# A change to a kernel

A Trainium2 kernel in Tile for eight cores. Each change is traced through the code before it is run; then its result is given, and at the end why.

## The inputs

From the reference program:

~~~python
kernel_name = 'mk_cond_resid_d1_seqx_r4_d36b50'
def setup_float32(seed: int=0):
    np.random.seed(seed)
    _w = jnp.asarray
    def _rec_inputs():
        import jax
        import jax.numpy as jnp
        _rk = jax.random.key(0)
        x = -0.0005207 + 1.001 * jax.random.normal(jax.random.fold_in(_rk, 1), (8, 512, 256), jnp.float32)
        _lenS = 512 - jax.random.randint(jax.random.fold_in(_rk, 7), (8,), 0, max(1, 512 // 4) + 1, jnp.int32)
        _lenS2 = 512 - jax.random.randint(jax.random.fold_in(_rk, 8), (8,), 0, max(1, 512 // 4) + 1, jnp.int32)
        fside_Bx8_0 = jax.random.uniform(jax.random.fold_in(_rk, 11), (8, 8), jnp.float32, 0.0, 0.556406)
        condB_sharedgateprob = jax.random.uniform(jax.random.fold_in(_rk, 12), (8,), jnp.float32, 0.0, 0.794948)
        return (x, fside_Bx8_0, condB_sharedgateprob)
    x, fside_Bx8_0, condB_sharedgateprob = _rec_inputs()
    def _L0_cond_setup():
        import jax, jax.numpy as jnp
        import numpy as np
        E, B, S, D, F = (8, 2, 256, 256, 1024)
        key = jax.random.key(0)
        ks = jax.random.split(key, 9)
        sc_d = 1.0 / np.sqrt(D)
        sc_f = 1.0 / np.sqrt(F)
        hidden_states = jax.random.normal(ks[0], (B, S, D), dtype=jnp.float32)
        gating_probs = jax.nn.softmax(jax.random.normal(ks[1], (B, E), dtype=jnp.float32), axis=-1)
        shared_gate_prob = jax.nn.sigmoid(jax.random.normal(ks[2], (B, 1), dtype=jnp.float32))
        Wg = jax.random.normal(ks[3], (E, D, F), dtype=jnp.float32) * sc_d
        Wu = jax.random.normal(ks[4], (E, D, F), dtype=jnp.float32) * sc_d
        Wd = jax.random.normal(ks[5], (E, F, D), dtype=jnp.float32) * sc_f
        Sg = jax.random.normal(ks[6], (D, F), dtype=jnp.float32) * sc_d
        Su = jax.random.normal(ks[7], (D, F), dtype=jnp.float32) * sc_d
        Sd = jax.random.normal(ks[8], (F, D), dtype=jnp.float32) * sc_f
        return {'hidden_states': hidden_states, 'gating_probs': gating_probs, 'shared_gate_prob': shared_gate_prob, 'Wg': Wg, 'Wu': Wu, 'Wd': Wd, 'Sg': Sg, 'Su': Su, 'Sd': Sd}
    _L0_cond_all = _L0_cond_setup()
    _L0_cond_in = {k: v for k, v in _L0_cond_all.items() if k in ('Wg', 'Wu', 'Wd', 'Sg', 'Su', 'Sd')}
    del _L0_cond_all
    return {'x': x, 'fside_Bx8_0': fside_Bx8_0, 'condB_sharedgateprob': condB_sharedgateprob, 'L0_cond_Wg': _L0_cond_in['Wg'], 'L0_cond_Wu': _L0_cond_in['Wu'], 'L0_cond_Wd': _L0_cond_in['Wd'], 'L0_cond_Sg': _L0_cond_in['Sg'], 'L0_cond_Su': _L0_cond_in['Su'], 'L0_cond_Sd': _L0_cond_in['Sd']}
def setup_inputs():
    return {k: jnp.asarray(v).astype(jnp.bfloat16) for k, v in setup_float32(0).items()}
~~~

## The kernel

This version passes the check below.

~~~python
from concourse import bass, mybir
from concourse.libnrt import PhysicalAddress, get_dma_mask_from_physical, logical_to_physical_core_id
from concourse.masks import make_identity
BF = mybir.dt.bfloat16
F32 = mybir.dt.float32
ACT = mybir.ActivationFunctionType
ALU = mybir.AluOpType
PE = mybir.EngineType.PE
POOL = mybir.EngineType.Pool
SP = mybir.EngineType.SP
AX = ("core_a", "core_b", "hbm")
NE = 9
NDEFER = 3
N_WARM = 8
def input_shard_spec():
    return {
        "x": (AX, None, None),
        "fside_Bx8_0": (AX, None),
        "condB_sharedgateprob": (AX,),
    }
def kernel(tc, ins, outs):
    nc = tc.nc
    x = ins["x"]
    Wg, Wu, Wd = ins["L0_cond_Wg"], ins["L0_cond_Wu"], ins["L0_cond_Wd"]
    Sg, Su, Sd = ins["L0_cond_Sg"], ins["L0_cond_Su"], ins["L0_cond_Sd"]
    out = outs[0]
    with (
        tc.sbuf_pool(name="const", bufs=1) as cpool,
        tc.sbuf_pool(name="wts", bufs=1) as wpool,
        tc.sbuf_pool(name="work", bufs=4) as work,
        tc.sbuf_pool(name="hp", bufs=8 * NDEFER + 5) as hp,
        tc.psum_pool(name="ps_o", bufs=1) as ps_o,
        tc.psum_pool(name="ps_gu", bufs=3) as ps_gu,
    ):
        warm = cpool.tile([128, 256], BF, name="warm")
        nc.vector.memset(warm[:], 0.5)
        x_sb = cpool.tile([128, 4, 256], BF, name="x_sb")
        for hf in range(2):
            nc.sync.dma_start(out=x_sb[:, 2 * hf:2 * hf + 2, :],
                              in_=x[0, hf * 256:(hf + 1) * 256, :].rearrange("(c p) d -> p c d", p=128))
        ident = cpool.tile([128, 128], BF, name="ident")
        make_identity(nc, ident[:])
        tbl = cpool.tile([128, 1], BF, name="tbl")
        nc.scalar.activation(tbl[:], warm[:, 0:1], ACT.Silu)
        gb = cpool.tile([128, 9], BF, name="gb")
        wg, wu, wd = [], [], []
        for e in range(NE):
            g_src = (Wg[e] if e < 8 else Sg[:, :]).rearrange("(k p) f -> p k f", p=128)
            u_src = (Wu[e] if e < 8 else Su[:, :]).rearrange("(k p) f -> p k f", p=128)
            d_src = (Wd[e] if e < 8 else Sd[:, :]).rearrange("(c p) d -> p c d", p=128)
            cuts = [(0, 2), (2, 4), (4, 8)] if e == 0 else [(0, 8)]
            gm, um, dm = {}, {}, {}
            for lo, hi in cuts:
                tg = wpool.tile([128, 2, (hi - lo) * 128], BF, name=f"wg{e}_{lo}")
                tu = wpool.tile([128, 2, (hi - lo) * 128], BF, name=f"wu{e}_{lo}")
                td = wpool.tile([128, hi - lo, 256], BF, name=f"wd{e}_{lo}")
                nc.sync.dma_start(out=tg[:], in_=g_src[:, :, lo * 128:hi * 128])
                nc.sync.dma_start(out=tu[:], in_=u_src[:, :, lo * 128:hi * 128])
                if e == 0 and lo == 0:
                    nc.sync.dma_start(out=gb[:, 0:8], in_=ins["fside_Bx8_0"][:, :].to_broadcast([128, 8]))
                    nc.sync.dma_start(out=gb[:, 8:9], in_=ins["condB_sharedgateprob"][:].unsqueeze(1).to_broadcast([128, 1]))
                nc.sync.dma_start(out=td[:], in_=d_src[:, lo:hi, :])
                for c in range(lo, hi):
                    gm[c] = (tg, (c - lo) * 128)
                    um[c] = (tu, (c - lo) * 128)
                    dm[c] = (td, c - lo)
            wg.append(gm)
            wu.append(um)
            wd.append(dm)
        coef = cpool.tile([128, 9], F32, name="coef")
        om = cpool.tile([128, 1], F32, name="om")
        nc.gpsimd.tensor_copy(out=coef[:, 8:9], in_=gb[:, 8:9])
        nc.gpsimd.tensor_scalar(out=om[:], in0=gb[:, 8:9], scalar1=-1.0, scalar2=1.0, op0=ALU.mult, op1=ALU.add)
        nc.gpsimd.tensor_scalar(out=coef[:, 0:8], in0=gb[:, 0:8], scalar1=om[:, 0:1], scalar2=None, op0=ALU.mult)
        mine = [cpool.tile([128, 256], BF, name=f"mine{s}") for s in range(4)]
        every = [cpool.tile([128, 8, 256], BF, name=f"every{s}") for s in range(4)]
        xT = [cpool.tile([128, 512], BF, name=f"xT{k}") for k in range(2)]
        po = [ps_o.tile([128, 2, 256], F32, name=f"po{i}") for i in range(2)]
        def down(e, c, h, s, first, last):
            nc.tensor.matmul(po[s % 2][:, s // 2, :], lhsT=h[:, s * 128:(s + 1) * 128], rhs=wd[e][c][0][:, wd[e][c][1], :],
                             start=first and s < 2, stop=last, skip_group_check=True)
        with (
            tc.manual_schedule(engines={PE}),
            tc.collective(replica_groups=[list(range(8))], shared_outs=[t[:] for t in every], sems=4) as cc,
        ):
            pw = ps_gu.tile([128, 256], F32, name="pw", tag="u")
            for i in range(N_WARM):
                nc.tensor.matmul(pw[:], lhsT=warm[:, 0:128], rhs=warm[:], start=True, stop=True)
            for hf in range(2):
                for k in range(2):
                    pt = ps_gu.tile([128, 256], BF, name="pt", tag="g" if k == 0 else "u")
                    for c in range(2):
                        nc.tensor.transpose(pt[:, c * 128:(c + 1) * 128], x_sb[:, 2 * hf + c, k * 128:(k + 1) * 128], ident[:])
                    (nc.vector.tensor_copy if k == 0 else nc.scalar.copy)(out=xT[k][:, hf * 256:(hf + 1) * 256], in_=pt[:])
            def gate_up(p, w, c, halves):
                t, o = w[c]
                for i in range(halves):
                    n = 512 // halves
                    for k in range(2):
                        nc.tensor.matmul(p[:, i * n:(i + 1) * n], lhsT=t[:, k, o:o + 128], rhs=xT[k][:, i * n:(i + 1) * n],
                                         start=k == 0 and i == 0, stop=k == 1 and i == halves - 1, skip_group_check=halves > 1)
            pend = []
            hs = []
            n = 0
            for e in range(NE):
                for c in range(8):
                    pg = ps_gu.tile([128, 512], F32, name="pg", tag="g")
                    pu = ps_gu.tile([128, 512], F32, name="pu", tag="u")
                    gate_up(pg, wg[e], c, 2 if e == 0 and c == 0 else 1)
                    gate_up(pu, wu[e], c, 1)
                    sg = work.tile([128, 512], BF, name="sg")
                    nc.scalar.activation(sg[:], pg[:], ACT.Silu)
                    h = hp.tile([128, 512], BF, name="h")
                    nc.vector.scalar_tensor_tensor(out=h[:], in0=pu[:], scalar=coef[:, e:e + 1], in1=sg[:], op0=ALU.mult, op1=ALU.mult)
                    if e >= NE - NDEFER:
                        hs.append((e, c, h))
                    else:
                        pend.append((e, c, h))
                    if len(pend) > 2 or (e >= NE - NDEFER and pend):
                        pe_, pc_, ph_ = pend.pop(0)
                        for s in range(4):
                            down(pe_, pc_, ph_, s, first=n == 0, last=False)
                        n += 1
            for s in range(4):
                for i, (e, c, h) in enumerate(hs):
                    down(e, c, h, s, first=False, last=i == len(hs) - 1)
                nc.vector.tensor_tensor(out=mine[s][:], in0=po[s % 2][:, s // 2, :], in1=x_sb[:, s, :], op=ALU.add)
            for arm in tc.SwitchCoreId([POOL, SP]):
                rank = arm.logical % 8
                base = arm.logical - rank
                phys = [logical_to_physical_core_id(base + r, arm.node_id_4) for r in range(8)]
                dst = PhysicalAddress.from_phys(phys[0], node_id=arm.node_id_4)
                masks = [get_dma_mask_from_physical(phys[r], phys[0]) for r in range(8)]
                if rank == 0:
                    cc.wait_entry_barrier(synchronizes=[every[0][:]])
                    total = sum(bin(m).count("1") for m in masks[1:])
                    for s in range(4):
                        nc.sync.dma_start(out=out[0, s * 128:(s + 1) * 128, :], in_=mine[s][:])
                        cc.wait_inc(cc.sems[s], total, acquire=[every[s][:]])
                        nc.sync.dma_start(out=out[1:8, s * 128:(s + 1) * 128, :].rearrange("b p d -> p b d"), in_=every[s][:, 1:8, :])
                else:
                    for s in range(4):
                        cc.remote_dma(every[s][:, rank, :], mine[s][:], remote_sem=cc.sems[s],
                                      pid=dst.pnc, routing_id=dst.rid, dma_engine_mask=masks[rank])
~~~

## The check

Each version is built for the chip and then run in the instruction-level simulator with its race detector on. The run must end, and the outputs must be finite and agree with the reference within bounds. A version can fail by a data race, a semaphore race, a deadlock, NaN or inf, wrong values, a read of memory that it has not written, or a refusal by the build. The simulator fills memory that was never written with NaN and refuses most reads of bytes that still belong to an earlier tile. Tile gives a tile its slot at its first write; tiles of one tag take their slots in the order in which the code first writes them, while other ready work may be reordered; a deadlock over slots is found when the kernel is built.

## Change 1, to the kernel above

~~~diff
--- before.py
+++ after.py
@@ -10,7 +10,10 @@
 SP = mybir.EngineType.SP
 AX = ("core_a", "core_b", "hbm")
 NE = 9
-NDEFER = 3
+PLAIN0 = 2
+PLAIN1 = 12
+RESERVE = 2
+LAG = 5
 N_WARM = 8
 def input_shard_spec():
     return {
@@ -28,9 +31,11 @@
         tc.sbuf_pool(name="const", bufs=1) as cpool,
         tc.sbuf_pool(name="wts", bufs=1) as wpool,
         tc.sbuf_pool(name="work", bufs=4) as work,
-        tc.sbuf_pool(name="hp", bufs=8 * NDEFER + 5) as hp,
+        tc.sbuf_pool(name="tp", bufs=2) as tp,
+        tc.sbuf_pool(name="hp", bufs=13) as hp,
+        tc.sbuf_pool(name="sp", bufs=9) as sp,
         tc.psum_pool(name="ps_o", bufs=1) as ps_o,
-        tc.psum_pool(name="ps_gu", bufs=3) as ps_gu,
+        tc.psum_pool(name="ps_gu", bufs=2) as ps_gu,
     ):
         warm = cpool.tile([128, 256], BF, name="warm")
         nc.vector.memset(warm[:], 0.5)
@@ -49,24 +54,23 @@
             u_src = (Wu[e] if e < 8 else Su[:, :]).rearrange("(k p) f -> p k f", p=128)
             d_src = (Wd[e] if e < 8 else Sd[:, :]).rearrange("(c p) d -> p c d", p=128)
             cuts = [(0, 2), (2, 4), (4, 8)] if e == 0 else [(0, 8)]
-            gm, um, dm = {}, {}, {}
+            gm, um = {}, {}
             for lo, hi in cuts:
                 tg = wpool.tile([128, 2, (hi - lo) * 128], BF, name=f"wg{e}_{lo}")
                 tu = wpool.tile([128, 2, (hi - lo) * 128], BF, name=f"wu{e}_{lo}")
-                td = wpool.tile([128, hi - lo, 256], BF, name=f"wd{e}_{lo}")
                 nc.sync.dma_start(out=tg[:], in_=g_src[:, :, lo * 128:hi * 128])
                 nc.sync.dma_start(out=tu[:], in_=u_src[:, :, lo * 128:hi * 128])
                 if e == 0 and lo == 0:
                     nc.sync.dma_start(out=gb[:, 0:8], in_=ins["fside_Bx8_0"][:, :].to_broadcast([128, 8]))
                     nc.sync.dma_start(out=gb[:, 8:9], in_=ins["condB_sharedgateprob"][:].unsqueeze(1).to_broadcast([128, 1]))
-                nc.sync.dma_start(out=td[:], in_=d_src[:, lo:hi, :])
                 for c in range(lo, hi):
                     gm[c] = (tg, (c - lo) * 128)
                     um[c] = (tu, (c - lo) * 128)
-                    dm[c] = (td, c - lo)
+            td = wpool.tile([128, 8, 256], BF, name=f"wd{e}")
+            nc.sync.dma_start(out=td[:], in_=d_src)
             wg.append(gm)
             wu.append(um)
-            wd.append(dm)
+            wd.append(td)
         coef = cpool.tile([128, 9], F32, name="coef")
         om = cpool.tile([128, 1], F32, name="om")
         nc.gpsimd.tensor_copy(out=coef[:, 8:9], in_=gb[:, 8:9])
@@ -75,10 +79,40 @@
         mine = [cpool.tile([128, 256], BF, name=f"mine{s}") for s in range(4)]
         every = [cpool.tile([128, 8, 256], BF, name=f"every{s}") for s in range(4)]
         xT = [cpool.tile([128, 512], BF, name=f"xT{k}") for k in range(2)]
-        po = [ps_o.tile([128, 2, 256], F32, name=f"po{i}") for i in range(2)]
-        def down(e, c, h, s, first, last):
-            nc.tensor.matmul(po[s % 2][:, s // 2, :], lhsT=h[:, s * 128:(s + 1) * 128], rhs=wd[e][c][0][:, wd[e][c][1], :],
-                             start=first and s < 2, stop=last, skip_group_check=True)
+        pb = [ps_o.tile([128, 2, 256], F32, name=f"pb{i}") for i in range(4)]
+        acc = cpool.tile([128, 4, 256], F32, name="acc")
+        def prod(i):
+            return pb[i // 2][:, i % 2, :]
+        def strassen_ops(hq, sq, tt, q, wt, sub):
+            lo = sub * 128
+            A11, A12, A22 = hq[:, 0, lo:lo + 128], hq[:, 1, lo:lo + 128], hq[:, 1, 256 + lo:384 + lo]
+            B11, B21, B22 = wt[:, 2 * q, 0:128], wt[:, 2 * q + 1, 0:128], wt[:, 2 * q + 1, 128:256]
+            S1, S2, S3, S4 = (sq[:, i, lo:lo + 128] for i in range(4))
+            T1, T2, T3, T4 = (tt[:, i, q, :] for i in range(4))
+            prods = [(0, A11, B11), (1, A12, B21), (3, A22, T4), (4, S1, T1), (5, S2, T2), (6, S3, T3), (2, S4, B22)]
+            return [(prod(p)[:, lo:lo + 128], p // 2, a, b) for p, a, b in prods]
+        opened = set()
+        def issue(ops, last):
+            for dst, bank, a, b in ops:
+                nc.tensor.matmul(dst, lhsT=a, rhs=b, start=bank not in opened, stop=last, skip_group_check=True)
+                opened.add(bank)
+        def finish_strassen(sub):
+            P = [prod(i)[:, sub * 128:(sub + 1) * 128] for i in range(7)]
+            lo, hi = sub, 2 + sub
+            t1, u2, u3, u4 = (cpool.tile([128, 128], F32, name=f"tmp{sub}_{i}")[:] for i in range(4))
+            def blk(t, s, j):
+                return t[:, s, j * 128:(j + 1) * 128]
+            add = nc.vector.tensor_tensor
+            nc.scalar.copy(out=t1, in_=P[0])
+            add(out=blk(acc, lo, 0), in0=P[1], in1=blk(x_sb, lo, 0), op=ALU.add)
+            add(out=u2, in0=P[5], in1=t1, op=ALU.add)
+            add(out=blk(acc, lo, 1), in0=P[2], in1=blk(x_sb, lo, 1), op=ALU.add)
+            add(out=u4, in0=P[4], in1=u2, op=ALU.add)
+            add(out=u3, in0=P[6], in1=u2, op=ALU.add)
+            add(out=blk(acc, hi, 0), in0=blk(x_sb, hi, 0), in1=P[3], op=ALU.subtract)
+            add(out=blk(acc, hi, 1), in0=P[4], in1=blk(x_sb, hi, 1), op=ALU.add)
+            for s, j, v in ((lo, 0, t1), (lo, 1, u4), (hi, 0, u3), (hi, 1, u3)):
+                nc.gpsimd.tensor_tensor(out=blk(acc, s, j), in0=blk(acc, s, j), in1=v, op=ALU.add)
         with (
             tc.manual_schedule(engines={PE}),
             tc.collective(replica_groups=[list(range(8))], shared_outs=[t[:] for t in every], sems=4) as cc,
@@ -99,10 +133,30 @@
                     for k in range(2):
                         nc.tensor.matmul(p[:, i * n:(i + 1) * n], lhsT=t[:, k, o:o + 128], rhs=xT[k][:, i * n:(i + 1) * n],
                                          start=k == 0 and i == 0, stop=k == 1 and i == halves - 1, skip_group_check=halves > 1)
-            pend = []
-            hs = []
-            n = 0
+            n_pairs = NE * 4
+            last = (n_pairs - PLAIN0 // 2, n_pairs - PLAIN1 // 2)
+            todo = [[], []]
+            done = [0, 0]
+            chunks = []
+            def step(sub, n):
+                while n > 0 and todo[sub]:
+                    ops = todo[sub][0][:n]
+                    issue(ops, done[sub] == last[sub] - 1)
+                    n -= len(ops)
+                    todo[sub][0] = todo[sub][0][len(ops):]
+                    if not todo[sub][0]:
+                        todo[sub].pop(0)
+                        done[sub] += 1
+                        if done[sub] == last[sub]:
+                            finish_strassen(sub)
             for e in range(NE):
+                tt = tp.tile([128, 4, 4, 128], BF, name="tt")
+                wv = wd[e][:].rearrange("p (q j) (n d) -> p q j n d", j=2, n=2)
+                B11, B12, B21, B22 = wv[:, :, 0, 0, :], wv[:, :, 0, 1, :], wv[:, :, 1, 0, :], wv[:, :, 1, 1, :]
+                nc.gpsimd.tensor_tensor(out=tt[:, 0], in0=B12, in1=B11, op=ALU.subtract)
+                nc.gpsimd.tensor_tensor(out=tt[:, 1], in0=B22, in1=tt[:, 0], op=ALU.subtract)
+                nc.gpsimd.tensor_tensor(out=tt[:, 2], in0=B22, in1=B12, op=ALU.subtract)
+                nc.gpsimd.tensor_tensor(out=tt[:, 3], in0=tt[:, 1], in1=B21, op=ALU.subtract)
                 for c in range(8):
                     pg = ps_gu.tile([128, 512], F32, name="pg", tag="g")
                     pu = ps_gu.tile([128, 512], F32, name="pu", tag="u")
@@ -110,21 +164,42 @@
                     gate_up(pu, wu[e], c, 1)
                     sg = work.tile([128, 512], BF, name="sg")
                     nc.scalar.activation(sg[:], pg[:], ACT.Silu)
-                    h = hp.tile([128, 512], BF, name="h")
-                    nc.vector.scalar_tensor_tensor(out=h[:], in0=pu[:], scalar=coef[:, e:e + 1], in1=sg[:], op0=ALU.mult, op1=ALU.mult)
-                    if e >= NE - NDEFER:
-                        hs.append((e, c, h))
-                    else:
-                        pend.append((e, c, h))
-                    if len(pend) > 2 or (e >= NE - NDEFER and pend):
-                        pe_, pc_, ph_ = pend.pop(0)
-                        for s in range(4):
-                            down(pe_, pc_, ph_, s, first=n == 0, last=False)
-                        n += 1
-            for s in range(4):
-                for i, (e, c, h) in enumerate(hs):
-                    down(e, c, h, s, first=False, last=i == len(hs) - 1)
-                nc.vector.tensor_tensor(out=mine[s][:], in0=po[s % 2][:, s // 2, :], in1=x_sb[:, s, :], op=ALU.add)
+                    if c % 2 == 0:
+                        hq = hp.tile([128, 2, 512], BF, name="hq")
+                    nc.vector.scalar_tensor_tensor(out=hq[:, c % 2, :], in0=pu[:], scalar=coef[:, e:e + 1], in1=sg[:], op0=ALU.mult, op1=ALU.mult)
+                    chunks.append((e, c, hq))
+                    pair = e * 4 + c // 2
+                    if c % 2 == 1 and pair < last[0]:
+                        w = 256 if pair < last[1] else 128
+                        sq = sp.tile([128, 4, 256], BF, name="sq")
+                        A11, A21 = hq[:, 0, 0:w], hq[:, 0, 256:256 + w]
+                        A12, A22 = hq[:, 1, 0:w], hq[:, 1, 256:256 + w]
+                        nc.vector.tensor_tensor(out=sq[:, 0, 0:w], in0=A21, in1=A22, op=ALU.add)
+                        nc.vector.tensor_tensor(out=sq[:, 1, 0:w], in0=sq[:, 0, 0:w], in1=A11, op=ALU.subtract)
+                        nc.vector.tensor_tensor(out=sq[:, 2, 0:w], in0=A11, in1=A21, op=ALU.subtract)
+                        nc.vector.tensor_tensor(out=sq[:, 3, 0:w], in0=A12, in1=sq[:, 1, 0:w], op=ALU.subtract)
+                        for sub in range(2):
+                            if pair < last[sub]:
+                                todo[sub].append(strassen_ops(hq, sq, tt, c // 2, wd[e], sub))
+                    if len(todo[0]) > 3:
+                        step(0, 4 - c % 2)
+                    if len(todo[1]) > LAG:
+                        step(1, 4 - c % 2)
+            def plain(s, n):
+                bank = ps_gu.tile([128, 256], F32, name=f"fin{s}", tag="g" if s < 2 else "u")
+                for i, (e, c, hq) in enumerate(chunks[-n:]):
+                    nc.tensor.matmul(bank[:], lhsT=hq[:, c % 2, s * 128:(s + 1) * 128], rhs=wd[e][:, c, :],
+                                     start=i == 0, stop=i == n - 1)
+                nc.vector.tensor_tensor(out=mine[s][:], in0=bank[:], in1=acc[:, s, :], op=ALU.add)
+            order = [0, 2, 1, 3]
+            step(0, 7 * n_pairs)
+            step(1, 7 * (len(todo[1]) - RESERVE))
+            plain(0, PLAIN0)
+            step(1, 7 * RESERVE)
+            plain(2, PLAIN0)
+            plain(1, PLAIN1)
+            plain(3, PLAIN1)
+            assert done == list(last)
             for arm in tc.SwitchCoreId([POOL, SP]):
                 rank = arm.logical % 8
                 base = arm.logical - rank
@@ -134,11 +209,11 @@
                 if rank == 0:
                     cc.wait_entry_barrier(synchronizes=[every[0][:]])
                     total = sum(bin(m).count("1") for m in masks[1:])
-                    for s in range(4):
+                    for s in order:
                         nc.sync.dma_start(out=out[0, s * 128:(s + 1) * 128, :], in_=mine[s][:])
                         cc.wait_inc(cc.sems[s], total, acquire=[every[s][:]])
                         nc.sync.dma_start(out=out[1:8, s * 128:(s + 1) * 128, :].rearrange("b p d -> p b d"), in_=every[s][:, 1:8, :])
                 else:
-                    for s in range(4):
+                    for s in order:
                         cc.remote_dma(every[s][:, rank, :], mine[s][:], remote_sem=cc.sems[s],
                                       pid=dst.pnc, routing_id=dst.rid, dma_engine_mask=masks[rank])
~~~

### Trace

1. The diff, in order.
   - Constants: NDEFER goes; PLAIN0 = 2, PLAIN1 = 12, RESERVE = 2 and LAG = 5 arrive.
   - Pools: `tp` has 2 slots, `hp` 13, `sp` 9; `ps_gu` drops from 3 to 2 bufs.
   - Weights: wd becomes one [128, 8, 256] tile per expert.
   - PSUM: `po` becomes four `pb` tiles holding seven products; fp32 `acc` and eight temporaries are new.
   - Helpers: `strassen_ops`, `issue` with `opened`, `finish_strassen`, `step`.
   - Loop: GpSimd builds `tt` per expert, Vector builds `sq` per chunk pair, and two queues `todo[0]`, `todo[1]` feed PE.
   - Tail: `step(0, ..)`, `step(1, ..)`, `plain`. The sends follow `order = [0, 2, 1, 3]`.

2. Space. Each `pb` tile is 2 × 256 × 4 = 2048 bytes, one bank, so four banks. `ps_gu` has tags g and u with 2 slots each, four more. Eight of eight fit. SBUF per partition is roughly 108 KiB of weights, 4 of `sg`, 8 of `tt`, 26 of `hq`, 18 of `sq` and 31 of constants: about 195 KiB against about 208 usable. This closes.

3. Operand legality. GpSimd touches only `wd`, `tt`, `acc` and temporaries, all SBUF. Each Vector add in `finish_strassen` has one PSUM input: `in0=P[5], in1=t1` has t1 in SBUF, and `in0=blk(x_sb, hi, 0), in1=P[3]` likewise. The Trainium skill's PSUM page allows at most one PSUM tensor input per Vector instruction. This closes.

4. Is the algebra right? S1 = A21+A22, S2 = S1-A11, S3 = A11-A21, S4 = A12-S2. T1 = B12-B11, T2 = B22-T1, T3 = B22-B12, T4 = T2-B21. With u2 = P0+P5, the blocks become P0+P1, P2+P4+u2, u2+P6-P3 and u2+P6+P4. These are the Winograd combinations. `lo, hi = sub, 2 + sub` matches token rows `lo` and `256 + lo`. Values are sound.

5. Could a start flag wipe a neighbour's sum? `start=bank not in opened` is true once per bank, in sub 0's first pair. Products 0, 3, 4 and 6 come first in their banks: (0, 1), (3, 2), (4, 5), (6). Later groups use disjoint columns, find clear bits and overwrite. The Trainium skill's PSUM page names this idiom as working, so the suspicion is answered. Sub 1 opens no bank again.

6. Queue sizes by hand. `last = (35, 30)`.
   - Sub 0: pair 3 at odd c makes the length 4, so 3 operations of pair 0 go; the next even c issues 4 and pops it. In general pair p-3 starts at pair p odd and ends at pair p+1 even.
   - Sub 1: pair 5 at odd c makes the length 6 > 5. In general pair p-5 starts at pair p odd and ends at pair p+1 even.
   - A middle trip, p = 20: sub 0 starts pair 17, sub 1 starts pair 15.

7. The end of the queues. Pair 29 is sub 1's last append. At pair 29 odd the queue is 24..29 and three operations of 24 go; at pair 30 even the other four finish 24. Now the length is 5 and `if len(todo[1]) > LAG` is false for good. Pairs 25, 26, 27, 28 and 29 stay in `todo[1]` through the loop's end. Sub 0 keeps going: pair 31 ends at pair 35 even, leaving pairs 32, 33 and 34.

8. Does `sp` hold this? At the write of `sq` for pair 34 the live ones are 25..29 and 31..33, since pair 30 ends at pair 34 even. With the new one that is nine of nine. Slots come from a free pool, so it takes the one pair 30 gave back. PE's last matmuls of pair 30 do not depend on pair 34. It fits exactly.

9. Does `hp` hold? At pair 35 the live tiles are at most 25..35, eleven of thirteen, including those `chunks[-12:]` reads. This closes.

10. Does `tp` hold? `tt = tp.tile([128, 4, 4, 128], BF, name="tt")` is made once per expert under one tag with two slots. tt of expert e serves pairs 4e..4e+3.
   - e = 2: it needs tt(0), pairs 0..3, released. Sub 1 finishes pair 3 at pair 9 even. Sub 0 first uses tt(2) for pair 8 at pair 11 odd. No cycle.
   - e = 7: it needs tt(5), pairs 20..23. Sub 1 finishes 23 at pair 29 even; sub 0 first needs tt(7) at pair 31 odd. No cycle.
   - e = 8: it needs one of tt(6), pairs 24..27, or tt(7), pairs 28..31, released. By step 7, sub 1's pairs 25, 26 and 27 still read tt(6), and 28 and 29 still read tt(7).

11. When are those readers issued? After the loop PE runs `step(0, 7 * n_pairs)`, then `step(1, 7 * (len(todo[1]) - RESERVE))`. The first issues sub 0's pairs 32, 33 and 34; the third operation of pair 32 is `(3, A22, T4)`, where T4 is `tt[:, 3, q, :]` of expert 8. The second issues pairs 25, 26 and 27, which read tt(6); the reserved 28 and 29 come after `plain(0, PLAIN0)`.

12. Could another order break the chain? `tc.manual_schedule(engines={PE})` keeps PE in written order, and both subs also accumulate into the same `pb` banks. `finish_strassen(0)` reads those banks between the two steps as well. So pair 32's matmul waits for GpSimd's write of tt(8), that write waits for a slot, the slot waits for sub 1's pairs 25..27, and those stand behind pair 32 on PE. Free-pool choice gives no escape, since tt(7) is released later still. The cycle is closed.

13. The remaining places, briefly. The fin tiles of `plain` take `ps_gu` slots after the last pg and pu are consumed. Each `mine[s]` is written before the send that reads it, and both ends of the transfer address the semaphore by s, so `order` changes no pairing. Neither adds a fault.

14. Weighing. Space, operands, algebra and PSUM flags all hold, and `sp` fits exactly. The `tt` pool needs three live tiles at the tail and has two. The cycle through PE order is present on every schedule and is met when slots are assigned during the build, before anything runs. The forecast is a deadlock.

Verdict before the run: it deadlocks (chance of passing: 4 in 100).

### Result

The version deadlocked.

~~~text
concourse.bass_interp.DeadlockException: Deadlock detected!
Tile tt_1429 (needed by I-1430, InstTensorTensor from kernel.py::156) is waiting for a slot of tag 'tt' (without tag= or offset=, a tile's tag is its name) of pool 'tp' (bufs=2); all of that tag's slots are held by tt_1125, tt_1282.
If the tiles on a line above must be live at the same time, raise bufs= for their tag or give some of them another tag.
Core 0, ins I-1431, InstTensorTensor from kernel.py::157 deadlocked waiting for instruction I-1430, InstTensorTensor from kernel.py::156 to complete in instruction I-1431
Core 0, ins I-1433, InstTensorTensor from kernel.py::159 deadlocked waiting for instruction I-1431, InstTensorTensor from kernel.py::157 to complete in instruction I-1433
Core 0, ins I-1552, InstMatmult from kernel.py::97 deadlocked waiting for instruction I-1433, InstTensorTensor from kernel.py::159 to complete in instruction I-1552
Core 0, ins I-1553, InstMatmult from kernel.py::97 deadlocked waiting for instruction I-1430, InstTensorTensor from kernel.py::156 to complete in instruction I-1553
Core 0, ins I-1553, InstMatmult from kernel.py::97 deadlocked waiting for instruction I-1552, InstMatmult from kernel.py::97 to start in instruction I-1553
Core 0, ins I-1554, InstMatmult from kernel.py::97 deadlocked waiting for instruction I-1431, InstTensorTensor from kernel.py::157 to complete in instruction I-1554
Core 0, ins I-1554, InstMatmult from kernel.py::97 deadlocked waiting for instruction I-1553, InstMatmult from kernel.py::97 to start in instruction I-1554
Core 0, ins I-1555, InstMatmult from kernel.py::97 deadlocked waiting for instruction I-1432, InstTensorTensor from kernel.py::158 to complete in instruction I-1555
Core 0, ins I-1556, InstMatmult from kernel.py::97 deadlocked waiting for instru
~~~

## Trying a fix

Step 10, with steps 11 and 12, found this. The message's `tt_1429` is expert 8's tile, likely held out by experts 6 and 7 as `tt_1125` and `tt_1282`; I-1552 is likely pair 32's T4 matmul. The tail needs three `tp` slots; the text is cut after I-1555.

~~~diff
--- before.py
+++ after.py
@@ -32,5 +32,5 @@
         tc.sbuf_pool(name="wts", bufs=1) as wpool,
         tc.sbuf_pool(name="work", bufs=4) as work,
-        tc.sbuf_pool(name="tp", bufs=2) as tp,
+        tc.sbuf_pool(name="tp", bufs=3) as tp,
         tc.sbuf_pool(name="hp", bufs=13) as hp,
         tc.sbuf_pool(name="sp", bufs=9) as sp,
~~~

With three slots, expert 8 needs only tt(5), whose last reader, pair 23 of sub 1, is issued at pair 29 even, before pair 32. The third tile costs 4 KiB, so about 199 of 208 KiB. `sp` peaks at nine of nine when pairs 33 and 34 are written, and `hp` at eleven of thirteen. The remaining risks are rounding of the bf16 sums in S and T and a fault in the tail that the deadlock hid. Chance of passing: 88 in 100.

The patched version passed the check.

The build now finishes and the simulator run ends with values within bounds, so `sp` at nine of nine and the bf16 sums hold for this check; the patched version was not run on a chip. The patch cures the fault for the check with a third `tt` slot, adds no order, keeps the whole change and costs 4096 bytes per partition. Naming I-1552 and the two holders rested on line numbers and names, as its two uses of "likely" say.

## Why change 1 failed

The deciding rule comes from Tile and the message: a tile takes its slot at its first write, and one tag shares `bufs` slots. A slot comes free only after its holder's last use.

Before the change nothing on PE waited for a recycled `tt` slot: `down` read weight tiles with names and slots of their own, and `hp` had 8 * 3 + 5 = 29 slots, room for the 24 `h` tiles left to the tail.

On a chip. The build stops while the instructions are being ordered, so no program exists and nothing reaches a chip.

The trace in hindsight. The forecast was right, and by the true cause. Steps 7 and 10 to 12 decided it, and they hold.

Step 3 is false in "GpSimd touches only `wd`, `tt`, `acc` and temporaries": it also reads `gb` and `om` and writes `coef` and `om`. All are SBUF tiles, so its conclusion stands.

The trace named no second fault, and the runs showed none. The failing run settles neither values nor the fit of `sp` and `hp`. The patched version, identical but for `bufs=3`, supports the trace's closings on algebra, flags, `sp`, `hp` and PSUM.

To carry over. When a work queue with a lag is drained in a tail on an in-order engine, list which pool tiles its leftover entries still read. Compare that count, plus any newer tile needed by work issued ahead of them, with the tag's `bufs`.
